# A change to a kernel

A Trainium2 kernel in raw Bass. Each change is traced through the code before it is run; then its result is given, and at the end why.

## The inputs

From the reference program:

~~~python
kernel_name = 'mk_conv_seq_d2_conv_nchw128_4f1c5e'
~~~

The reference program's inputs, by name, type and shape:

~~~text
x: float32 [4, 128, 64, 64]
L0_conv_norm_w: float32 [128]
L0_conv_norm_b: float32 [128]
L0_conv_qkv_w: float32 [384, 128]
L0_conv_qkv_b: float32 [384]
L0_conv_proj_w: float32 [128, 128]
L0_conv_proj_b: float32 [128]
L1_conv_w1: float32 [128, 128, 3, 3]
L1_conv_g1: float32 [128]
L1_conv_b1: float32 [128]
L1_conv_w_off: float32 [18, 128, 3, 3]
L1_conv_b_off: float32 [18]
L1_conv_w2: float32 [128, 128, 3, 3]
L1_conv_g2: float32 [128]
L1_conv_b2: float32 [128]
~~~

## The kernel

This version passes the check below. Parts that the changes do not touch are left out, as marked.

~~~python
import math
import concourse.bass as bass
from concourse import mybir
from contextlib import ExitStack
F32 = mybir.dt.float32
F16 = mybir.dt.float16
I32 = mybir.dt.int32
ALU = mybir.AluOpType
ACT = mybir.ActivationFunctionType
AX = mybir.AxisListType
B, C, HH, WW = 4, 128, 64, 64
N = HH * WW
NG_SIZE = C // 32
EPS = 1e-5
NCH = N // 512
QT = N // 128
CH = 1024
CPT = N // CH
CPI = QT * CPT
KT = CH // 128
DT = (7, 7, 7, 7)
VW = 130
# ... lines 23 to 25 left out
TAPS = 9
NOFF = 2 * TAPS
OPEN = 64
TW = 4
GROUPS = B * N // 128
GPI = N // 128
HALF = 16
NHALF = GROUPS // HALF
WR = TW + 2 + 2 * 2
WC = 12
KW = WR * WC
# ... lines 37 to 40 left out
SLOTS = WW // TW + 2
PITCH = TW * SLOTS
GUARD = 64
IMG_ROWS = HH + 2
ROWS = 448
# ... lines 46 to 51 stand in the diff
V_NW, V_NB, V_BQ, V_BK, V_BV, V_BP, V_G1, V_B1, V_G2, V_B2, V_BO = range(W_VEC, W_VEC + 11)
W_A = W_VEC + 11
W_OFF = W_A
W_1 = W_OFF + TAPS * NOFF
W_2 = W_1 + TAPS * C
W_ALL = W_2 + TAPS * C
# ... lines 58 to 62 left out
K_LO = K_JC + TAPS * WC
# ... lines 64 to 66 left out
K_SEL = K_CB + 3
K_ALL = K_SEL + NOFF
# ... lines 69 to 72 left out
def build(nc, x, weights, consts, out):
    x1_dram = nc.dram_tensor("x1_scratch", [B, C, N], F32, kind="Internal").ap()
    xt_dram = nc.dram_tensor("xt_scratch", [ROWS * PITCH, 2 * C], F16, kind="Internal").ap()
# ... lines 76 to 79 left out
    with ctx:
        def sem(name):
            return ctx.enter_context(nc.semaphore(name))
        def sb_in(scope, name, shape, dt):
            return scope.enter_context(nc.sbuf_tensor(name, shape, dt))
        WF = sb_in(ctx, "weights_f32", [128, W_ALL], F32)
        WH = sb_in(ctx, "weights_hi", [128, H_ALL], F16)
        WL = sb_in(ctx, "weights_lo", [128, H_ALL], F16)
        CN = sb_in(ctx, "constants", [128, K_LO], F32)
        OW = sb_in(ctx, "offset_w", [128, 2, TAPS, 32], F16)
        SM = sb_in(ctx, "small", [128, 64], F32)
        CNT = sb_in(ctx, "pass_counts", [1, 3], I32)
        WG = sb_in(ctx, "conv1_w", [128, 2, 4, 3, C], F16)
        WGh, WGl = WG[:, 0], WG[:, 1]
        ident = CN[:, K_ID:K_ID + 128]
        l0 = ExitStack()
# ... lines 96 to 107 stand in the diff
        PTh = [sb_in(l0, f"probsT_hi{j}", [128, KT - d, 128], F16) for j, d in enumerate(DT)]
        PTl = [sb_in(l0, f"probsT_lo{j}", [128, KT - d, 128], F16) for j, d in enumerate(DT)]
        ACC = sb_in(l0, "values_sum", [128, 2, VW], F32)
        ON = sb_in(l0, "attn_rows", [128, 128], F32)
        RC = sb_in(l0, "sum_inverse", [128, 2, 1], F32)
        XR = sb_in(l0, "x_residual", [128, 2, 128], F32)
        XO = sb_in(l0, "x1_out", [128, 2, 128], F32)
        NM = sb_in(l0, "neg_max", [128, 2, CPT], F32)
# ... lines 116 to 124 stand in the diff
        CL = sb_in(l1, "late_constants", [128, K_ALL - K_LO], F32)
# ... lines 126 to 160 stand in the diff
        FX = [WF[:, W_A:W_A + PIECE], WF[:, W_A + PIECE:W_A + 2 * PIECE], wg[:, 0:2 * PIECE].bitcast(F32), xs.bitcast(F32), XT[:, :], XM[:, :]]
        for k in range(NBUF - 1):
            xw = XW[:, k, :, :].rearrange("p t c -> p (t c)").bitcast(F32)
            FX += [xw[:, 0:PIECE], xw[:, PIECE:2 * PIECE]]
        FX += [ss[:, 0:PIECE], ss[:, PIECE:2 * PIECE]]
        xw = XW[:, NBUF - 1, :, :].rearrange("p t c -> p (t c)").bitcast(F32)
        FX += [xw[:, 0:PIECE], xw[:, PIECE:2 * PIECE]]
        l1.close()
        PS = ctx.enter_context(nc.psum_tensor("psum", [128, 8, 512], F32))
# ... lines 170 to 181 left out
        s_pz = sem("pool_cleared")
# ... lines 183 to 185 left out
        s_xo = [sem(f"x1_stored{i}") for i in range(2)]
        s_xc = [sem(f"rows_loaded{i}") for i in range(4)]
        s_xs = [sem(f"xt_stored{i}") for i in range(2)]
        s_ld = [sem(f"windows_loaded{i}") for i in range(NBUF)]
# ... lines 190 to 194 left out
        names = dict(
# ... lines 196 to 207 left out
            l1="bn_steps", l1p="bn_rstd", fg="flag_steps", fz="z_cleared", fr="final_sum", fa="final_relu")
        s = {k: sem(v) for k, v in names.items()}
        def after(eng, key, count):
            eng.wait_ge(s[key], count + OPEN)
        def stored(eng, slot_sem, n):
            eng.wait_ge(slot_sem, n * 16 + OPEN)
# ... lines 214 to 224 left out
        def _(sp):
# ... lines 226 to 230 left out
            sp.dma_start(WF[:, W_A:W_ALL], weights[:, W_A:W_ALL]).then_inc(s_wb, 16)
            sp.wait_ge(s_open, 1)
            def x1_store(g):
# ... lines 234 to 239 stand in the diff
                    for j in range(CPT):
                        U = b * CPI + t * CPT + j
                        sp.wait_ge(s["pl"], U + 1 + OPEN)
                        sp.wait_ge(s["av"], U - 3 + OPEN)
# ... lines 244 to 246 left out
                        if j == 3 and nb < B:
                            sp.wait_ge(s["hl"], nb * NCH + OPEN)
                            sp.dma_start(XIN[:, :], x[nb]).then_inc(s_x, 16)
                        if j == 0:
                            sp.wait_ge(s["x1"], T_ - 1 + OPEN)
# ... lines 252 to 273 stand in the diff
                for rb in range(NCH):
                    after(sp, "xe", b * NCH + (rb + 1))
                    for r in range(TW):
                        slot = (b * IMG_ROWS + (GUARD + 8 * rb)) * PITCH + (1 + r * SLOTS)
                        dst = bass.AP(xt_dram.tensor, slot * (2 * C), [[PITCH * 2 * C, 8], [2 * C, WW // TW], [1, 2 * C]])
                        sp.dma_start(dst, XS[:, rb % 2, r, :]).then_inc(s_xs[rb % 2], 16)
# ... lines 280 to 282 left out
            with sp.Fori(0, ry) as iy_:
                iy = sp.snap(iy_, min_val=0, max_val=SY - 1)
                with sp.Fori(0, rx) as ix_:
# ... lines 286 to 288 left out
                    def windows(b, i):
# ... lines 290 to 292 left out
                        for a in range(WC // TW):
                            src = bass.AP(xt_dram.tensor, (slot + a) * (2 * C),
                                          [[PITCH * 2 * C, WR], [SLOTS * 2 * C, TW], [1, WW // TW * 2 * C]])
                            sp.dma_start(XW[WR * TW * a:WR * TW * a + WR * TW, i % NBUF, :, :], src).then_inc(s_ld[i % NBUF], 16)
# ... lines 297 to 315 left out
            for i in range(4 * B):
# ... lines 317 to 325 left out
                sp.dma_start(FX[i], x1_dram[i // 4, :, PIECE * (i % 4):PIECE * (i % 4) + PIECE]).then_inc(s_fx[i // 4], 16)
# ... lines 327 to 331 left out
        def _(po):
            po.memset(SM[:, 0:1], -0.5).then_inc(s_pz, 1)
            po.memset(SM[:, 1:2], 1.0).then_inc(s_pz, 1)
            for k in s:
                po.sem_inc(s[k], OPEN)
            for k in s_xo + s_xs + s_tr:
# ... lines 338 to 344 stand in the diff
            after(po, "gn", GN_STEPS)
            for c in range(NCH):
# ... lines 347 to 349 left out
            woff = WF[:, W_OFF:W_1].rearrange("p (k o) -> p k o", k=TAPS)
            po.tensor_scalar(OW[:, 0, :, 0:NOFF], woff, 1.0, None, ALU.mult).then_inc(s_wc, 1)
            po.tensor_scalar(WH[:, H_2:H_ALL], WF[:, W_2:W_ALL], 1.0, None, ALU.mult).then_inc(s_wc, 1)
            po.wait_ge(s_wc, 2)
            po.tensor_tensor(OW[:, 1, :, 0:NOFF], woff, OW[:, 0, :, 0:NOFF], ALU.subtract).then_inc(s_wc, 1)
            po.tensor_tensor(WL[:, H_2:H_ALL], WF[:, W_2:W_ALL], WH[:, H_2:H_ALL], ALU.subtract).then_inc(s_wc, 1)
            po.wait_ge(s_wc, 4)
            def unit(b, t, par, j, scores, late2, late4, final, phase):
                if scores:
                    U = b * CPI + t * CPT + j
                    after(po, "ph", U + 1)
                    po.tensor_tensor(PH[j][:, 1, :], P[:, j, 0:128 * DT[j]], PH[j][:, 0, :], ALU.subtract).then_inc(s["pl"], 1)
# ... lines 362 to 364 left out
            def extra(b, t, j, phase):
                if phase == T_GROUP and j == 1:
# ... lines 367 to 372 stand in the diff
                half = WF[:, 0:3 * C].rearrange("p (d c) -> p d c", d=3)
                after(po, "wg", k)
# ... lines 375 to 384 left out
                elif k == 5:
                    op = po.tensor_tensor(new[:, 2], half, g[:, :, 1], ALU.subtract)
                elif k < 10:
                    op = po.tensor_scalar(WGh[:, k - 6], new[:, k - 7] if k > 6 else g[:, :, 0], 1.0, None, ALU.mult)
# ... lines 389 to 403 stand in the diff
                after(po, "clo", n - 3)
                xc = XC[:, rb % 4, :, :]
                ends = [xc[:, :, k:k + WW].rearrange("p r (i e) -> p e r i", e=2) for k in (0, 1, 2)]
# ... lines 407 to 413 stand in the diff
                po.memset(t[:, 0, :], 0.0)
                po.memset(t[:, HH + 1, :], 0.0)
                po.memset(t[:, 1:HH + 1, 0:1], 0.0)
                po.memset(t[:, 1:HH + 1, WW + 1:WW + 2], 0.0).then_inc(s_pz, 1)
            after(po, "l1", L1_VAR1)
            po.tensor_tensor(SM[:, 12:13], SM[:, 11:12], SM[:, 0:1], ALU.pow).then_inc(s["l1p"], 1)
            def first_distances(k):
# ... lines 421 to 424 left out
                if k < 4:
                    j = CN[:, K_JR:K_JC].rearrange("p (k j) -> p k j", k=TAPS)[:, None, :, :].to_broadcast([128, 4, TAPS, WR])
                    d = OFF[:, gs, 0:TAPS][:, :, :, None].to_broadcast([128, 4, TAPS, WR])
                    ins = po.tensor_tensor(HX[:, 0, gs, :, :], j, d, ALU.subtract)
                else:
                    j = CN[:, K_JC:K_LO].rearrange("p (k j) -> p k j", k=TAPS)[:, None, :, :].to_broadcast([128, 4, TAPS, WC])
                    d = OFF[:, gs, TAPS:NOFF][:, :, :, None].to_broadcast([128, 4, TAPS, WC])
                    ins = po.tensor_tensor(HY[:, 0, gs, :, :], j, d, ALU.subtract)
# ... lines 433 to 439 left out
            def distances(hid, q0, hb, which):
                if which == 0:
                    after(po, "pr", hid * HALF - HALF)
                    po.tensor_tensor(HX[:, hb, :, :, :],
                                     CN[:, K_JR:K_JC].rearrange("p (k j) -> p k j", k=TAPS)[:, None, :, :].to_broadcast([128, HALF, TAPS, WR]),
                                     OFF[:, bass.ds(q0, HALF), 0:TAPS][:, :, :, None].to_broadcast([128, HALF, TAPS, WR]),
                                     ALU.subtract).then_inc(s["hd"], 1)
                else:
                    po.tensor_tensor(HY[:, hb, :, :, :],
                                     CN[:, K_JC:K_LO].rearrange("p (k j) -> p k j", k=TAPS)[:, None, :, :].to_broadcast([128, HALF, TAPS, WC]),
                                     OFF[:, bass.ds(q0, HALF), TAPS:NOFF][:, :, :, None].to_broadcast([128, HALF, TAPS, WC]),
                                     ALU.subtract).then_inc(s["hd"], 1)
            def interp(q, hb, g):
                after(po, "tt", q * 3 - 3)
                for a in range(WC // TW):
                    last = po.tensor_tensor(SS[:, g % 2, :, WR * TW * a:WR * TW * a + WR * TW].rearrange("p k (j x) -> p k j x", j=WR),
                                            HX[:, hb, g, :, :, None].to_broadcast([128, TAPS, WR, TW]),
                                            HY[:, hb, g, :, None, TW * a:TW * a + TW].to_broadcast([128, TAPS, WR, TW]), ALU.mult)
                last.then_inc(s["pr"], 1)
# ... lines 459 to 482 left out
        def _(act):
            act.wait_ge(s_set, 2)
            act.activation(WH[:, 0:H_2], WF[:, 0:H_2], ACT.Copy).then_inc(s_wh, 1)
            def unit(b, t, par, j, scores, late2, late4, final, phase):
                U = b * CPI + t * CPT + j
                T_ = b * QT + t
                if final and j == 0:
                    after(act, "rc", T_ - 1)
                    after(act, "ft", T_ - 2)
                    act.activation(ON[:, :], ACC[:, par, 0:128], ACT.Copy, scale=RC[:, par, :]).then_inc(s["on"], 1)
# ... lines 493 to 496 left out
                if late2:
# ... lines 498 to 500 left out
                    act.activation(PTh[k][:, :, :].rearrange("p m q -> p (m q)"), PS[:, 4 + j % 2, 0:CH - 128 * DT[k]],
                                   ACT.Copy).then_inc(s["hi"], 1)
                if scores:
# ... lines 504 to 507 left out
                    act.activation(P[:, j, :], sc, ACT.Exp, bias=NB[:, par, j:j + 1]).then_inc(s["exp"], 1)
                    after(act, "exp", U + 1)
                    act.wait_ge(s_tr[j], T_ * 16 + OPEN)
                    act.activation(PH[j][:, 0, :], P[:, j, 0:128 * DT[j]], ACT.Copy).then_inc(s["ph"], 1)
                    if j == 3:
                        after(act, "nm", T_ + 1)
                        after(act, "oc", U - 7)
                        act.activation(AL[:, par, :], NM[:, par, :], ACT.Exp, scale=-1.0, bias=NMF[:, par, :]).then_inc(s["al"], 1)
            def h_hi(b, c):
                if c == 0 and b:
                    after(act, "qkv", b * (3 * NCH))
                after(act, "h32", b * NCH + (c + 1))
                act.activation(HNh[:, 512 * c:512 * c + 512], XIN[:, 512 * c:512 * c + 512], ACT.Copy).then_inc(s["hh"], 1)
# ... lines 521 to 530 stand in the diff
                if u % 2 == 0 and u // 2 < NCH:
                    h_hi(0, u // 2)
                if u >= 3:
                    qkv_hi(0, *FIRST[u - 3], (u - 3) % 8)
# ... lines 535 to 555 stand in the diff
            with act.Fori(1, B) as b:
                conv1_image(b, False)
            for m in range(B * NCH - 3, B * NCH):
                conv1_copy(m, m % NCH)
            after(act, "l1", L1_AB1)
            after(act, "ye", B * NCH)
            def h1_staged(m, par):
                after(act, "xt", m + 1)
                act.wait_ge(s_xs[par], (m - par) * 32 + OPEN)
                src = PS[:, 4 + par, :].rearrange("p (t c) -> p t c", c=C)
                act.activation(XS[:, par, :, 0:C], src, ACT.Copy).then_inc(s["xth"], 1)
            def offset_rows(m, par):
                after(act, "of", m + 1)
                after(act, "ot", m - 1)
                for y in range(2):
                    band = slice(256 * y, 256 * y + 256)
                    dst = OE[:, par, band].rearrange("p (t r x) -> p t r x", r=TW, x=TW)
                    src = PS[:, par, band].rearrange("p (r t x) -> p t r x", r=TW, x=TW)
                    last = act.activation(dst, src, ACT.Identity, bias=vec(V_BO))
                last.then_inc(s["oe"], 1)
# ... lines 576 to 579 left out
            def hats(hid, hb, step):
                shift = SM[:, 32 + step % 2:33 + step % 2]
                dst = (HX, HY)[step % 2][:, hb, :, :, :]
                if step < 2:
                    after(act, "hd", hid * 2 + (step + 1))
                    act.activation(dst, dst, ACT.Abs, bias=shift).then_inc(s["hb"], 1)
                else:
                    after(act, "hb", hid * 2 + (step - 1))
                    act.activation(dst, dst, ACT.Relu, scale=-1.0, bias=1.0).then_inc(s["hx"], 1)
# ... lines 589 to 593 left out
            def offset_image(b, rbs, first, hoist=False):
                for rb in rbs:
                    n = b * NCH + rb
                    if rb < NCH:
# ... lines 598 to 600 left out
                        act.activation(HT[:, rb % 4, :], ys, ACT.Relu, scale=SM[:, 13:14], bias=SM[:, 15:16]).then_inc(s["hA"], 1)
# ... lines 602 to 614 left out
            def interp_hi(q, g, i):
# ... lines 616 to 619 left out
                dst = STh[0:KW, g % 2, :, 3 * i:3 * i + 3, :].rearrange("p t k x -> p k t x")
                act.activation(dst, src, ACT.Copy).then_inc(s["th"], 1)
            def sampled(q, g, i):
# ... lines 623 to 627 left out
                dst = SOh[:, g % 2, :, 16 * t0:16 * (t0 + nt)].rearrange("p k (t x) -> p t k x", x=16)
# ... lines 629 to 659 left out
        def _(ve):
# ... lines 661 to 668 left out
            def unit(b, t, par, j, scores, late2, late4, final, phase):
# ... lines 670 to 713 left out
            def gn_stats(b, c):
# ... lines 715 to 723 left out
            def gn_channel(b):
# ... lines 725 to 730 left out
                ve.bn_aggr(SM[:, 4:6], ST6[:, :, :].rearrange("p a b -> p (a b)")).then_inc(s["gn"], 1 if b == 0 else 2)
                after(ve, "gn", g0 + 2)
                ve.scalar_tensor_tensor(SM[:, 5:6], SM[:, 4:5], SM[:, 4:5], SM[:, 5:6], ALU.mult, ALU.add).then_inc(s["gn"], 1)
            def gn_group(b, gbank):
# ... lines 735 to 738 left out
                ve.scalar_tensor_tensor(SM[:, 6:7], SM[:, 9:10], SM[:, 9:10], SM[:, 10:11], ALU.mult, ALU.subtract).then_inc(s["gn"], 1)
                after(ve, "gn", g0 + 5)
                ve.tensor_scalar(SM[:, 7:8], SM[:, 6:7], -1.0, EPS, ALU.mult, ALU.add).then_inc(s["gn"], 1)
            def gn_affine(b):
# ... lines 743 to 748 left out
                ve.tensor_tensor(SM[:, 18:19], vec(V_NB), SM[:, 17:18], ALU.subtract).then_inc(s["gn"], 1)
# ... lines 750 to 753 left out
            def h_lo(b, c):
                after(ve, "hh", b * NCH + (c + 1))
                sl = slice(512 * c, 512 * c + 512)
                ve.tensor_tensor(HNl[:, sl], XIN[:, sl], HNh[:, sl], ALU.subtract).then_inc(s["hl"], 1)
# ... lines 758 to 765 left out
            link(ve.tensor_tensor(WL[:, 0:H_2], WF[:, 0:H_2], WH[:, 0:H_2], ALU.subtract))
            ve.tensor_tensor(SM[:, 3:4], PS[:, 7, 0:1], vec(V_BP), ALU.add).then_inc(s_ws, 1)
            ve.wait_ge(s_ws, 1)
            gn_affine(0)
# ... lines 770 to 782 stand in the diff
                    h_lo(0, u // 2)
                if u >= 3:
                    qkv_lo(0, *FIRST[u - 3], (u - 3) % 8)
            def extra(b, t, j, phase):
                if phase == T_STATS and j == 0:
                    gn_chunk(b + 1, t - T_STATS)
                if phase == T_GROUP and j == 0:
                    gn_channel(b + 1)
                if phase == T_GROUP and j == 1:
                    gn_group(b + 1, 4)
                if phase == T_GROUP and j == 2:
                    gn_affine(b + 1)
                if phase == T_H and j == 1:
# ... lines 796 to 806 stand in the diff
                ve.tensor_tensor(EO[:, rb % 2, 0, :], m2, S1[:, rb % 2, :], ALU.add).then_inc(s["eo"], 1)
                ve.tensor_tensor(EO[:, rb % 2, 1, :], S1[:, rb % 2, :], m2, ALU.subtract).then_inc(s["eo"], 1)
            def conv1_y(m, rb):
                after(ve, "eo", 2 * m + 2)
                y = Y[:, :, :].rearrange("p b n -> p (b n)")[:, bass.ds(m * 512, 512)].rearrange("p (r i e) -> p e r i", i=WW // 2, e=2)
                m03 = PS[:, 2 * (rb % 4), :].rearrange("p (e r i) -> p e r i", e=2, i=WW // 2)
                eo = EO[:, rb % 2, :, :].rearrange("p e (r i) -> p e r i", i=WW // 2)
# ... lines 814 to 816 left out
                bs = BS[:, bass.ds(m, 1), :].rearrange("p a n -> p (a n)")
                ve.bn_stats(bs, Y[:, :, :].rearrange("p b n -> p (b n)")[:, bass.ds(m * 512, 512)]).then_inc(s["bs"], 1)
# ... lines 819 to 825 stand in the diff
                    if rb >= 4 or not first:
                        conv1_stats(n - 4)
            conv1_image(0, True)
            with ve.Fori(1, B) as b:
# ... lines 830 to 836 left out
            def l1(ins):
                lstep[0] += 1
                ins.then_inc(s["l1"], 1)
# ... lines 840 to 853 left out
            def offset_finish(b, step):
                f0 = b * FIN
                od = OFF[:, bass.ds(b * GPI, GPI), :]
                if step == 0:
                    after(ve, "ocp", b * NCH + NCH)
                    ins = ve.tensor_tensor(od, od, low, ALU.max)
                elif step == 1:
                    after(ve, "fin", f0 + 1)
                    ins = ve.tensor_tensor(od, od, HIGH[:, :, :], ALU.min)
# ... lines 863 to 866 left out
            def h1_split(b, rbs, first):
                for rb in rbs:
                    n = b * NCH + rb
                    if rb < NCH:
# ... lines 871 to 874 left out
                        ve.tensor_copy(PDh[w], ht).then_inc(s["dsh"], 1)
                        after(ve, "dsh", n + 1)
                        ve.tensor_tensor(PDl[w], ht, PDh[w], ALU.subtract).then_inc(s["hp"], 1)
# ... lines 878 to 897 left out
            def interp_lo(q, g, i):
                after(ve, "th", q * 3 + (i + 1))
                src = PS[0:KW, i, 0:384].rearrange("p (k t x) -> p k t x", k=3, t=8)
                hi = STh[0:KW, g % 2, :, 3 * i:3 * i + 3, :].rearrange("p t k x -> p k t x")
                lo = STl[0:KW, g % 2, :, 3 * i:3 * i + 3, :].rearrange("p t k x -> p k t x")
                ve.tensor_tensor(lo, src, hi, ALU.subtract).then_inc(s["tl"], 1)
            def sampled_lo(q, g, i):
# ... lines 905 to 907 left out
                hi = SOh[:, g % 2, :, 16 * t0:16 * (t0 + nt)].rearrange("p k (t x) -> p t k x", x=16)
                lo = SOl[:, g % 2, :, 16 * t0:16 * (t0 + nt)].rearrange("p k (t x) -> p t k x", x=16)
# ... lines 910 to 916 left out
            with ve.Fori(0, passes) as n:
                def flag(step):
# ... lines 919 to 923 left out
                    else:
                        ins = ve.scalar_tensor_tensor(CNT[0:1, :], CL[0:1, K_CA - K_LO:K_CB - K_LO], SM[0:1, 30:31],
# ... lines 926 to 928 left out
                def z_stats(h, c):
                    after(ve, "z", n * GROUPS + h * HALF + (4 * c + 4))
                    bs = BS[:, bass.ds(h * 4 + c, 1), :].rearrange("p a n -> p (a n)")
                    ve.bn_stats(bs, yflat[:, bass.ds(h * (HALF * 128) + c * 512, 512)]).then_inc(s["bs"], 1)
# ... lines 933 to 967 left out
        def _(pe):
            def three(dst, lh, ll, rh, rl, start, stop):
                pe.matmul(dst, lh, rh, start=start, stop=False)
                pe.matmul(dst, lh, rl, start=False, stop=False)
                return pe.matmul(dst, ll, rh, start=False, stop=stop)
            pe.wait_ge(s_w, 16)
            pe.matmul(PS[:, 7, 0:1], WF[:, W_PROJ:W_PROJ + C], vec(V_BV), start=True, stop=True).then_inc(s_bp, 1)
            pe.matmul(PS[:, 6, 0:C], WF[:, 2 * C:3 * C], WF[:, W_PROJ:W_PROJ + C], start=True, stop=True).then_inc(s_bp, 1)
            pe.wait_ge(s_k, 16)
            def scores_of(b, U, t, j):
                after(pe, "exp", U - 1)
                qs = bass.ds(t * 128, 128)
# ... lines 980 to 986 stand in the diff
                after(pe, "lo", U - 1)
                for m in range(DT[j], KT):
                    at = 128 * (m - DT[j])
                    last = pe.transpose(PS[:, bank, at:at + 128], P[:, j, 128 * m:128 * m + 128], ident)
                last.then_inc(s["T"], 1)
            def values(p, U, T_, j):
                after(pe, "lo", U + 1)
                after(pe, "oc", U - 1)
                for n in range(KT):
                    m = (n + DT[j]) % KT
                    if m == 0:
                        pe.wait_ge(s_tr[j], T_ * 16 + (16 + OPEN))
# ... lines 999 to 1007 stand in the diff
                T_ = b * QT + t
                if scores:
                    if phase == 0 and j == 0:
                        after(pe, "evl", (b + 1) * (3 * NCH) if b else len(FIRST))
                    if b == 0 and phase == T_STATS and j == 0:
                        after(pe, "evl", 3 * NCH)
# ... lines 1014 to 1039 left out
            def group_means(b, bank):
                after(pe, "gn", b * GN_STEPS + 3)
                pe.matmul(PS[:, bank, 0:2], CN[:, K_GRP:K_GRP + 128], SM[:, 4:6], start=True, stop=True).then_inc(s["gp"], 1)
            def qkv(b, c, kind, bank):
# ... lines 1044 to 1046 left out
                if kind < 2:
                    w = slice(kind * C, kind * C + C)
                    last = three(PS[:, bank, :], WH[:, w], WL[:, w], HNh[:, cs], HNl[:, cs], True, True)
                else:
                    w = slice(2 * C, 3 * C)
                    for i in range(4):
                        m = slice(512 * c + 128 * i, 512 * c + 128 * i + 128)
                        last = three(PS[:, bank, 128 * i:128 * i + 128], HNh[:, m], HNl[:, m], WH[:, w], WL[:, w], True, True)
                last.then_inc(s["qkv"], 1)
# ... lines 1056 to 1058 left out
            for u in range(len(FIRST)):
                if u >= 8:
                    after(pe, "evl", u - 7)
                qkv(0, *FIRST[u], u % 8)
            def extra(b, t, j, phase):
                if phase == T_GROUP and j == 1:
                    after(pe, "x1", b * QT + (t - 1))
# ... lines 1066 to 1072 stand in the diff
                    after(pe, "clo", b * NCH + min(rb + 2, NCH))
                    after(pe, "ye", b * NCH + (rb - 3))
                    for v in (2, 3, 0, 1):
                        dst = PS[:, 2 * (rb % 4) + v // 2, 256 * (v % 2):256 * (v % 2) + 256]
                        for dx in range(3):
                            wh, wl = WGh[:, v, dx, :], WGl[:, v, dx, :]
                            rows = slice(8 * rb + dx, 8 * rb + dx + 8)
                            vh, vl = (t[:, v, rows, :].rearrange("p r i -> p (r i)") for t in (VH, VL))
                            last = three(dst, wh, wl, vh, vl, dx == 0, dx == 2)
                    last.then_inc(s["cv"], 1)
            after(pe, "ye", B * NCH)
            after(pe, "bs", B * NCH)
            pe.wait_ge(s_pz, 10)
            pe.wait_ge(s_wc, 4)
            pe.wait_ge(s_kl, 16)
            def offset_image(b, rbs, first):
                for rb in rbs:
                    n = b * NCH + rb
                    if rb < NCH:
                        after(pe, "hA", n + 1)
                        after(pe, "xe", n - 1)
                        for r in range(TW):
                            src = HT[:, rb % 4, :].rearrange("p (i r) -> p r i", r=TW)[:, r, :]
                            last = pe.transpose(PS[:, 4 + rb % 2, 128 * r:128 * r + 128], src, ident)
                        last.then_inc(s["xt"], 1)
                        after(pe, "hp", b * NCH + min(rb + 2, NCH))
                        after(pe, "oe", n - 1)
                        for i in range(3 * TAPS):
# ... lines 1101 to 1104 left out
                            dst = PS[g:g + 32, rb % 2, :].rearrange("p (r w) -> p r w", w=WW)
                            last = pe.matmul(dst, OW[:, int(term == 1), k, :], (PDh, PDh, PDl)[term][win], start=i < 4,
                                             stop=i >= 3 * TAPS - 4, tile_position=(0, g))
                        last.then_inc(s["of"], 1)
                    if rb >= 2 or not first:
                        after(pe, "oe", n - 1)
                        after(pe, "ocp", n - 3)
                        for t in range(4):
                            tt = slice(128 * t, 128 * t + 128)
                            last = pe.matmul(PS[:, 2 + rb % 2, NOFF * t:NOFF * t + NOFF], OE[:, rb % 2, tt], CL[:, K_SEL - K_LO:K_ALL - K_LO], start=True, stop=True)
                        last.then_inc(s["ot"], 1)
# ... lines 1116 to 1119 left out
            def interp_transposes(q, g):
                after(pe, "pr", q + 1)
                for i in range(3):
                    after(pe, "tl", q * 3 + (i - 2))
                    for k in range(3):
                        last = pe.transpose(PS[0:KW, i, 128 * k:128 * k + 128], SS[:, g % 2, 3 * i + k, :], ident)
                    last.then_inc(s["tt"], 1)
            def sample(q, g, i):
# ... lines 1128 to 1131 left out
                for t in range(t0, t0 + nt):
                    xw = XW[0:KW, (g // 2) % NBUF, 8 * (g % 2) + t, :]
                    sh = STh[0:KW, g % 2, t, :, :].rearrange("p k x -> p (k x)")
                    sl = STl[0:KW, g % 2, t, :, :].rearrange("p k x -> p (k x)")
                    last = three(PS[:, 3 + i, 144 * (t - t0):144 * (t - t0) + 144], xw[:, 0:C], xw[:, C:2 * C], sh, sl, True, True)
                last.then_inc(s["mm"], 1)
            def conv2(q, g, dx):
# ... lines 1139 to 1141 left out
                for k in range(3 * dx, 3 * dx + 3):
                    w = slice(H_2 + k * C, H_2 + k * C + C)
                    last = three(PS[:, 6 + g % 2, 0:128], WH[:, w], WL[:, w], SOh[:, g % 2, k, :], SOl[:, g % 2, k, :], k == 0, k == TAPS - 1)
# ... lines 1145 to 1150 left out
            with pe.Fori(0, passes) as n:
                def eight_tiles(h, gs, first):
                    hid = n * (GROUPS // 8) + h
                    for g in gs:
# ... lines 1155 to 1157 left out
                        for i in range(3):
                            if g <= 8 and (g or not first):
                                p = (g - 1) % 8
                                if i == 0 and p % 2 == 0:
                                    pe.wait_ge(s_ld[(p // 2) % NBUF], (hid + 1) * 48)
# ... lines 1163 to 1174 left out
    return FIRST.index((c, kind)) if (c, kind) in FIRST else len(FIRST) + c - 1
def schedule(eng, unit, extra):
    def tile(b, t, par, phase):
        for j in range(CPT):
            first, past = b == 0 and phase == 0, phase is None
            scores = not past
            late2 = not (first and j < 2) if not past else t == QT and j < 2
            late4 = not first if not past else t == QT
            final = not (b == 0 and phase in (0, 1))
            if scores or late2 or late4 or j < 2:
                unit(b, t, par, j, scores, late2, late4, final, phase)
            extra(b, t, j, phase)
    def tiles(b, t0, t1, phase):
        with eng.Fori(t0 // 2, t1 // 2) as i:
            for par in range(2):
                tile(b, i * 2 + par, par, phase)
    for b in range(B):
        for t in (0, 1):
            tile(b, t, t, t)
        if b + 1 < B:
            tiles(b, T_STATS, T_GROUP, T_STATS)
            tile(b, T_GROUP, 0, T_GROUP)
            tile(b, T_GROUP + 1, 1, -1)
            for t in range(T_H, T_QKV):
                tile(b, t, t % 2, T_H)
            for t in range(T_QKV, T_REST):
# ... lines 1201 to 1209 stand in the diff
    from concourse.bass_utils import run_bass_kernel_spmd as run
    a = {k: np.asarray(v) for k, v in inputs.items()}
    def taps(w):
        return w.reshape(w.shape[0], C, TAPS).transpose(1, 2, 0).reshape(C, -1)
    cols = [a["L0_conv_norm_w"], a["L0_conv_norm_b"], *a["L0_conv_qkv_b"].reshape(3, C), a["L0_conv_proj_b"],
            a["L1_conv_g1"], a["L1_conv_b1"], a["L1_conv_g2"], a["L1_conv_b2"], np.pad(a["L1_conv_b_off"], (0, C - NOFF))]
# ... lines 1216 to 1244 left out
~~~

## The check

Each version is built for the chip and then run in the instruction-level simulator with its race detector on. The run must end, and the outputs must be finite and agree with the reference within bounds. A version can fail by a data race, a semaphore race, a deadlock, NaN or inf, wrong values, a read of memory that it has not written, or a refusal by the build. The simulator fills memory that was never written with NaN and refuses most reads of bytes that still belong to an earlier tile.

## Change 1, to the kernel above

~~~diff
--- before.py
+++ after.py
@@ -46,6 +46,8 @@
 ZREP = ROWS * PITCH * 2 * C // (128 * 768)
 NBUF = 4
 PIECE = 1024
+EARLY = 3
+T_CONV, LAST = QT - 4, 99
 SECT = ((0, 3), (3, 3), (6, 2))
 W_QKV, W_PROJ = 0, 3 * C
 W_VEC = W_PROJ + C
@@ -96,12 +98,14 @@
         XIN = sb_in(l0, "x_image", [128, N], F32)
         HNh = sb_in(l0, "h_hi", [128, N], F16)
         HNl = sb_in(l0, "h_lo", [128, N], F16)
-        Qh = sb_in(l0, "q_hi", [128, 2, N], F16)
-        Ql = sb_in(l0, "q_lo", [128, 2, N], F16)
-        Kh = sb_in(l0, "k_hi", [128, 2, N], F16)
-        Kl = sb_in(l0, "k_lo", [128, 2, N], F16)
-        Vh = sb_in(l0, "vT_hi", [128, 2, N // 128, VW], F16)
-        Vl = sb_in(l0, "vT_lo", [128, 2, N // 128, 128], F16)
+        Qh, Ql, Kh, Kl, Vh, Vl = [], [], [], [], [], []
+        for p in range(2):
+            for t, name in ((Qh, "q_hi"), (Ql, "q_lo"), (Kh, "k_hi"), (Kl, "k_lo")):
+                t.append(sb_in(l0, f"{name}{p}", [128, N], F16))
+            Vh.append(sb_in(l0, f"vT_hi{p}", [128, N // 128, VW], F16))
+            Vl.append(sb_in(l0, f"vT_lo{p}", [128, N // 128, 128], F16))
+            if p == 0:
+                ST6 = sb_in(l0, "gn_stats", [128, NCH, 6], F32)
         P = sb_in(l0, "probs", [128, CPT, CH], F32)
         PH = [sb_in(l0, f"probs_split{j}", [128, 2, 128 * d], F16) for j, d in enumerate(DT)]
         PDT = [sb_in(l0, f"probsT_dma{j}", [128, 2, d, 128], F16) for j, d in enumerate(DT)]
@@ -116,9 +120,38 @@
         NB = sb_in(l0, "exp_bias", [128, 2, CPT], F32)
         NMF = sb_in(l0, "neg_max_row", [128, 2, 1], F32)
         AL = sb_in(l0, "chunk_factor", [128, 2, CPT], F32)
-        ST6 = sb_in(l0, "gn_stats", [128, NCH, 6], F32)
         l0.close()
         l1 = ExitStack()
+        l1a = ExitStack()
+        XC = sb_in(l1a, "x1_rows", [128, 4, 8, WW + 2], F32)
+        S1 = sb_in(l1a, "conv1_copy", [128, 2, 256], F32)
+        EO = sb_in(l1a, "conv1_pair", [128, 2, 2, 256], F32)
+        l1a.close()
+        l1b = ExitStack()
+        HT = sb_in(l1b, "h1_rows", [128, 4, 512], F32)
+        OE = sb_in(l1b, "offset_rows", [128, 2, 512], F32)
+        HIGH = sb_in(l1b, "offset_high", [128, GPI, NOFF], F32)
+        PDh = sb_in(l1b, "padded_hi", [128, HH + 2, WW + 2], F16)
+        PDl = sb_in(l1b, "padded_lo", [128, HH + 2, WW + 2], F16)
+        l1c = ExitStack()
+        VF = sb_in(l1c, "conv1_in", [128, 4, 4, 8, WW // 2], F32)
+        VH = sb_in(l1c, "conv1_in_hi", [128, 4, HH + 2, WW // 2], F16)
+        VL = sb_in(l1c, "conv1_in_lo", [128, 4, HH + 2, WW // 2], F16)
+        l1c.close()
+        l1b.close()
+        l1d = ExitStack()
+        SS = sb_in(l1d, "interp", [128, 2, TAPS, KW], F32)
+        STh = sb_in(l1d, "interpT_hi", [128, 2, 8, TAPS, 16], F16)
+        STl = sb_in(l1d, "interpT_lo", [128, 2, 8, TAPS, 16], F16)
+        SOh = sb_in(l1d, "sampled_hi", [128, 2, TAPS, 128], F16)
+        SOl = sb_in(l1d, "sampled_lo", [128, 2, TAPS, 128], F16)
+        XM = sb_in(l1d, "x1_piece_middle", [128, PIECE], F32)
+        l1d.close()
+        sb_in(l1, "earlier_stages", [128, 8004], F32)
+        XW = sb_in(l1, "xt_windows", [128, NBUF, WW // TW, 2 * C], F16)
+        HX = sb_in(l1, "row_hats", [128, 2, HALF, TAPS, WR], F32)
+        HY = sb_in(l1, "col_hats", [128, 2, HALF, TAPS, WC], F32)
+        XT = sb_in(l1, "x1_piece_top", [128, PIECE], F32)
         Y = sb_in(l1, "y1_then_z", [128, B, N], F32)
         OFF = sb_in(l1, "offsets", [128, B * 32, NOFF], F32)
         BS = sb_in(l1, "bn_stats", [128, B * NCH, 6], F32)
@@ -126,35 +159,6 @@
         XS = sb_in(l1, "xt_stage", [128, 2, 4, 2 * C], F16)
         ZT = sb_in(l1, "zeros_f16", [128, 768], F16)
         FLR = sb_in(l1, "largest_row", [1, 128], F32)
-        l1a = ExitStack()
-        PDh = sb_in(l1a, "padded_hi", [128, HH + 2, WW + 2], F16)
-        PDl = sb_in(l1a, "padded_lo", [128, HH + 2, WW + 2], F16)
-        l1e = ExitStack()
-        XC = sb_in(l1e, "x1_rows", [128, 4, 8, WW + 2], F32)
-        VF = sb_in(l1e, "conv1_in", [128, 4, 4, 8, WW // 2], F32)
-        VH = sb_in(l1e, "conv1_in_hi", [128, 4, HH + 2, WW // 2], F16)
-        VL = sb_in(l1e, "conv1_in_lo", [128, 4, HH + 2, WW // 2], F16)
-        S1 = sb_in(l1e, "conv1_copy", [128, 2, 256], F32)
-        EO = sb_in(l1e, "conv1_pair", [128, 2, 2, 256], F32)
-        l1e.close()
-        l1d = ExitStack()
-        HT = sb_in(l1d, "h1_rows", [128, 4, 512], F32)
-        OE = sb_in(l1d, "offset_rows", [128, 2, 512], F32)
-        HIGH = sb_in(l1d, "offset_high", [128, GPI, NOFF], F32)
-        XW = sb_in(l1d, "xt_windows", [128, NBUF, WW // TW, 2 * C], F16)
-        HX = sb_in(l1d, "row_hats", [128, 2, HALF, TAPS, WR], F32)
-        HY = sb_in(l1d, "col_hats", [128, 2, HALF, TAPS, WC], F32)
-        XT = sb_in(l1d, "x1_piece_top", [128, PIECE], F32)
-        l1d.close()
-        l1a.close()
-        l1b = ExitStack()
-        SS = sb_in(l1b, "interp", [128, 2, TAPS, KW], F32)
-        STh = sb_in(l1b, "interpT_hi", [128, 2, 8, TAPS, 16], F16)
-        STl = sb_in(l1b, "interpT_lo", [128, 2, 8, TAPS, 16], F16)
-        SOh = sb_in(l1b, "sampled_hi", [128, 2, TAPS, 128], F16)
-        SOl = sb_in(l1b, "sampled_lo", [128, 2, TAPS, 128], F16)
-        XM = sb_in(l1b, "x1_piece_middle", [128, PIECE], F32)
-        l1b.close()
         wg = WG[:, :, :, :, :].rearrange("p a v d c -> p (a v d c)")
         xs = XS[:, :, :, :].rearrange("p a r c -> p (a r c)")
         ss = SS[:, :, :, :].rearrange("p a k w -> p (a k w)")
@@ -234,6 +238,9 @@
                 b, t = divmod(g, QT)
                 sp.wait_ge(s["x1"], g + 1 + OPEN)
                 sp.dma_start(x1_dram[b, :, 128 * t:128 * t + 128], XO[:, t % 2, :]).then_inc(s_xo[t % 2], 16)
+            def rows_load(b, rb):
+                rows = x1_dram[b, :, 512 * rb:512 * rb + 512].rearrange("c (r w) -> c r w", w=WW)
+                sp.dma_start(XC[:, rb % 4, :, 1:WW + 1], rows).then_inc(s_xc[rb % 4], 16)
             for b in range(B):
                 for t in range(QT):
                     T_ = b * QT + t
@@ -252,22 +259,28 @@
                             sp.dma_start(XR[:, t % 2, :], x[b, :, 128 * t:128 * t + 128]).then_inc(s_xr[t % 2], 16)
                         if j == 3 and T_ >= 2:
                             x1_store(T_ - 2)
+                        if b == B - 1 and t == T_CONV + 1:
+                            if j == 0:
+                                sp.wait_ge(s_pz, 5)
+                            rows_load(0, j)
             for t in (B * QT - 2, B * QT - 1):
                 x1_store(t)
-            for par in range(2):
-                sp.wait_ge(s_xo[par], B * QT // 2 * 16 + OPEN)
-            sp.wait_ge(s_pz, 5)
             zeros = xt_dram.rearrange("(p a b) c -> p a (b c)", p=128, b=3)
-            with sp.Fori(0, B) as b:
+            def conv1_rows(b, first):
                 for rb in range(NCH):
-                    after(sp, "vf", b * NCH + (rb - 3))
-                    rows = x1_dram[b, :, 512 * rb:512 * rb + 512].rearrange("c (r w) -> c r w", w=WW)
-                    sp.dma_start(XC[:, rb % 4, :, 1:WW + 1], rows).then_inc(s_xc[rb % 4], 16)
+                    if not first or rb >= 4:
+                        after(sp, "vf", b * NCH + (rb - 3))
+                        rows_load(b, rb)
                     if rb < 7:
                         if rb == 0:
                             sp.wait_ge(s_pz, 8)
                         zs = bass.ds(b * (ZREP // 4) + rb * (ZREP // 28), ZREP // 28)
                         sp.dma_start(zeros[:, zs, :], ZT[:, None, :].to_broadcast([128, ZREP // 28, 768])).then_inc(s_zf, 16)
+            conv1_rows(0, True)
+            for par in range(2):
+                sp.wait_ge(s_xo[par], B * QT // 2 * 16 + OPEN)
+            with sp.Fori(1, B) as b:
+                conv1_rows(b, False)
             sp.dma_start(CL[:, :], consts[:, K_LO:K_ALL]).then_inc(s_kl, 16)
             sp.wait_ge(s_zf, 16 * 28)
             for b in range(B):
@@ -338,7 +351,8 @@
                 po.sem_inc(k, OPEN)
             po.sem_inc(s_open, 1)
             po.memset(OW[:, :, :, :], 0.0).then_inc(s_pz, 1)
-            po.memset(Vh[:, :, :, 128:129], 1.0).then_inc(s_pz, 1)
+            po.memset(Vh[0][:, :, 128:129], 1.0)
+            po.memset(Vh[1][:, :, 128:129], 1.0).then_inc(s_pz, 1)
             po.wait_ge(s_pz, 4)
             after(po, "gn", 6)
             po.tensor_tensor(SM[:, 8:9], SM[:, 7:8], SM[:, 0:1], ALU.pow).then_inc(s["rs"], 1)
@@ -367,6 +381,17 @@
                     rstd(b + 1)
                 if b == 0 and phase == T_H and (t - T_H) * CPT + j < 14:
                     conv1_weights((t - T_H) * CPT + j)
+                if phase == LAST and t == T_CONV and j == 0:
+                    clear_borders()
+                if phase == LAST and t > T_CONV and j == 3:
+                    conv1_in(0, t - T_CONV - 1)
+            def clear_borders():
+                po.memset(XC[:, :, :, 0:1], 0.0)
+                po.memset(XC[:, :, :, WW + 1:WW + 2], 0.0).then_inc(s_pz, 1)
+                for t in (VH, VL):
+                    po.memset(t[:, :, 0, :], 0.0)
+                    po.memset(t[:, :, HH + 1, :], 0.0).then_inc(s_pz, 1)
+                po.wait_ge(s_pz, 5)
             def conv1_weights(k):
                 g = WF[:, W_1:W_2].rearrange("p (d y c) -> p d y c", d=3, y=3)
                 new = WF[:, W_2:W_2 + TAPS * C].rearrange("p (n d c) -> p n d c", n=3, d=3)
@@ -389,15 +414,6 @@
                 elif k < 14:
                     op = po.tensor_tensor(WGl[:, k - 10], new[:, k - 11] if k > 10 else g[:, :, 0], WGh[:, k - 10], ALU.subtract)
                 op.then_inc(s["wg"], 1)
-            schedule(po, unit, extra)
-            after(po, "x1", B * QT)
-            po.memset(XC[:, :, :, 0:1], 0.0)
-            po.memset(XC[:, :, :, WW + 1:WW + 2], 0.0).then_inc(s_pz, 1)
-            for t in (VH, VL):
-                po.memset(t[:, :, 0, :], 0.0)
-                po.memset(t[:, :, HH + 1, :], 0.0).then_inc(s_pz, 1)
-            po.memset(ZT[:, :], 0.0).then_inc(s_pz, 1)
-            po.wait_ge(s_pz, 5)
             def conv1_in(b, rb):
                 n = b * NCH + rb
                 po.wait_ge(s_xc[rb % 4], (b * 2 + (rb // 4 + 1)) * 16)
@@ -407,7 +423,12 @@
                 po.tensor_tensor(VF[:, rb % 4, 0:2, :, :], ends[0], ends[2], ALU.subtract)
                 po.tensor_tensor(VF[:, rb % 4, 2, :, :], ends[1][:, 0], ends[1][:, 1], ALU.add)
                 po.tensor_tensor(VF[:, rb % 4, 3, :, :], ends[1][:, 1], ends[1][:, 0], ALU.subtract).then_inc(s["vf"], 1)
-            with po.Fori(0, B) as b:
+            schedule(po, unit, extra)
+            after(po, "x1", B * QT)
+            po.memset(ZT[:, :], 0.0).then_inc(s_pz, 1)
+            for rb in range(EARLY, NCH):
+                conv1_in(0, rb)
+            with po.Fori(1, B) as b:
                 for rb in range(NCH):
                     conv1_in(b, rb)
             for t in (PDh, PDl):
@@ -521,10 +542,10 @@
             def qkv_hi(b, c, kind, bank):
                 after(act, "qkv", order(b, c, kind) + 1)
                 if kind == 2:
-                    act.activation(Vh[:, b % 2, 4 * c:4 * c + 4, 0:128], PS[:, bank, :].rearrange("p (m o) -> p m o", m=4),
+                    act.activation(Vh[b % 2][:, 4 * c:4 * c + 4, 0:128], PS[:, bank, :].rearrange("p (m o) -> p m o", m=4),
                                    ACT.Copy).then_inc(s["evh"], 1)
                 else:
-                    dst = (Qh, Kh)[kind][:, b % 2, 512 * c:512 * c + 512]
+                    dst = (Qh, Kh)[kind][b % 2][:, 512 * c:512 * c + 512]
                     bias = SM[:, 2:3] if kind == 0 else vec(V_BK)
                     act.activation(dst, PS[:, bank, :], ACT.Identity, bias=bias).then_inc(s["evh"], 1)
             for u in range(len(FIRST) + 3):
@@ -535,21 +556,24 @@
             def extra(b, t, j, phase):
                 if phase == T_H and j == 1:
                     h_hi(b + 1, t - T_H)
-            schedule(act, unit, extra)
-            after(act, "x1", B * QT)
-            act.wait_ge(s_pz, 7)
+                if phase == LAST and t > T_CONV + 1 and j == 0:
+                    conv1_hi(0, t - T_CONV - 2)
             def conv1_hi(b, rb):
                 n = b * NCH + rb
                 after(act, "vf", n + 1)
                 after(act, "cv", b * NCH + (min(rb + 2, NCH) - NCH))
                 act.activation(VH[:, :, 1 + 8 * rb:9 + 8 * rb, :], VF[:, rb % 4, :, :, :], ACT.Copy).then_inc(s["chi"], 1)
+            schedule(act, unit, extra)
+            after(act, "x1", B * QT)
+            act.wait_ge(s_pz, 7)
             def conv1_copy(m, rb):
                 after(act, "cv", m + 1)
                 after(act, "eo", 2 * m - 2)
                 act.activation(S1[:, rb % 2, :], PS[:, 2 * (rb % 4) + 1, 0:256], ACT.Copy).then_inc(s["m1"], 1)
             def conv1_image(b, first):
                 for rb in range(NCH):
-                    conv1_hi(b, rb)
+                    if rb >= EARLY or not first:
+                        conv1_hi(b, rb)
                     if rb >= 3 or not first:
                         conv1_copy(b * NCH + (rb - 3), (rb - 3) % NCH)
             conv1_image(0, True)
@@ -770,13 +794,13 @@
             def qkv_lo(b, c, kind, bank):
                 after(ve, "evh", order(b, c, kind) + 1)
                 if kind == 2:
-                    ve.tensor_tensor(Vl[:, b % 2, 4 * c:4 * c + 4, :], PS[:, bank, :].rearrange("p (m o) -> p m o", m=4),
-                                     Vh[:, b % 2, 4 * c:4 * c + 4, 0:128], ALU.subtract).then_inc(s["evl"], 1)
+                    ve.tensor_tensor(Vl[b % 2][:, 4 * c:4 * c + 4, :], PS[:, bank, :].rearrange("p (m o) -> p m o", m=4),
+                                     Vh[b % 2][:, 4 * c:4 * c + 4, 0:128], ALU.subtract).then_inc(s["evl"], 1)
                 else:
                     hi, lo = ((Qh, Ql), (Kh, Kl))[kind]
                     sl = slice(512 * c, 512 * c + 512)
                     bias = SM[:, 2:3] if kind == 0 else vec(V_BK)
-                    ve.scalar_tensor_tensor(lo[:, b % 2, sl], PS[:, bank, :], bias, hi[:, b % 2, sl],
+                    ve.scalar_tensor_tensor(lo[b % 2][:, sl], PS[:, bank, :], bias, hi[b % 2][:, sl],
                                             ALU.add, ALU.subtract).then_inc(s["evl"], 1)
             for u in range(len(FIRST) + 3):
                 if u % 2 == 0 and u // 2 < NCH:
@@ -796,11 +820,13 @@
                     h_affine(b + 1, t - T_H)
                 if phase == T_H and j == 2:
                     h_lo(b + 1, t - T_H)
-            schedule(ve, unit, extra)
+                if phase == LAST and t > T_CONV + 1 and j == 2:
+                    conv1_lo(0, t - T_CONV - 2)
             def conv1_lo(b, rb):
                 after(ve, "chi", b * NCH + (rb + 1))
                 rows = slice(1 + 8 * rb, 9 + 8 * rb)
                 ve.tensor_tensor(VL[:, :, rows, :], VF[:, rb % 4, :, :, :], VH[:, :, rows, :], ALU.subtract).then_inc(s["clo"], 1)
+            schedule(ve, unit, extra)
             def conv1_pair(m, rb):
                 after(ve, "m1", m + 1)
                 m2 = PS[:, 2 * (rb % 4) + 1, 256:512]
@@ -819,7 +845,8 @@
             def conv1_image(b, first):
                 for rb in range(NCH):
                     n = b * NCH + rb
-                    conv1_lo(b, rb)
+                    if rb >= EARLY or not first:
+                        conv1_lo(b, rb)
                     if rb >= 3 or not first:
                         conv1_pair(n - 3, (rb - 3) % NCH)
                         conv1_y(n - 3, (rb - 3) % NCH)
@@ -980,7 +1007,7 @@
                 p = b % 2
                 for e in range(2):
                     ks = slice(CH * j + 512 * e, CH * j + 512 * e + 512)
-                    last = three(PS[:, 2 * (j % 2) + e, :], Qh[:, p, qs], Ql[:, p, qs], Kh[:, p, ks], Kl[:, p, ks], True, True)
+                    last = three(PS[:, 2 * (j % 2) + e, :], Qh[p][:, qs], Ql[p][:, qs], Kh[p][:, ks], Kl[p][:, ks], True, True)
                 last.then_inc(s["S"], 1)
             def transposes(U, j, bank):
                 after(pe, "exp", U + 1)
@@ -999,9 +1026,9 @@
                     th, tl = (PTh[j][:, m - DT[j], :], PTl[j][:, m - DT[j], :]) if m >= DT[j] else (PDT[j][:, 0, m, :], PDT[j][:, 1, m, :])
                     v = 8 * j + m
                     dst = PS[:, 6 + j % 2, 0:129]
-                    pe.matmul(dst, th, Vh[:, p, v, 0:129], start=n == 0, stop=False)
-                    pe.matmul(dst[:, 0:128], th, Vl[:, p, v, :], start=False, stop=False)
-                    last = pe.matmul(dst, tl, Vh[:, p, v, 0:129], start=False, stop=n == KT - 1)
+                    pe.matmul(dst, th, Vh[p][:, v, 0:129], start=n == 0, stop=False)
+                    pe.matmul(dst[:, 0:128], th, Vl[p][:, v, :], start=False, stop=False)
+                    last = pe.matmul(dst, tl, Vh[p][:, v, 0:129], start=False, stop=n == KT - 1)
                 last.then_inc(s["av"], 1)
             def unit(b, t, par, j, scores, late2, late4, final, phase):
                 U = b * CPI + t * CPT + j
@@ -1066,7 +1093,6 @@
                     group_means(b + 1, 4)
                     after(pe, "gn", (b + 1) * GN_STEPS + 4)
             schedule(pe, unit, extra)
-            after(pe, "x1", B * QT)
             after(pe, "wg", 14)
             with repeat(pe, 0, B) as b:
                 for rb in range(NCH):
@@ -1201,9 +1227,14 @@
                 tile(b, t, t % 2, T_QKV)
             tiles(b, T_REST, QT, T_REST)
         else:
-            tiles(b, 2, QT, -1)
+            tiles(b, 2, T_CONV, -1)
+            for t in range(T_CONV, QT):
+                tile(b, t, t % 2, LAST)
     for t in (QT, QT + 1):
         tile(B - 1, t, t % 2, None)
+        if t == QT:
+            extra(B - 1, t, 0, LAST)
+            extra(B - 1, t, 2, LAST)
 def kernel(**inputs):
     import numpy as np
     import concourse.bacc as bacc
~~~

### Trace

**Step 1. The hunks in order.**
1. New constants: `EARLY = 3`, `T_CONV = QT - 4` = 28, `LAST = 99`.
2. Q, K and V become one tensor per parity. `ST6` moves between parity 0 and parity 1.
3. The l1 tensors are laid out again: l1a, l1b with l1c inside, l1d, the filler `earlier_stages`, then `XW` to `XT`, then `Y` onward. The old scopes go.
4. sp gains `rows_load`. Four loads of image 0 move into tile 29 of the last image, and the `s_xo` wait moves behind `conv1_rows(0, True)`.
5. po: two memsets of `Vh`. `clear_borders` runs at tile 28 and `conv1_in(0, 0..2)` at tiles 29 to 31. The `ZT` memset stays after x1.
6. act and ve: new `Vh`/`Qh` indexing; `conv1_hi` and `conv1_lo` of rows 0 to 2 move into tiles 30, 31 and QT.
7. PE: new indexing; `after(pe, "x1", B * QT)` is removed.
8. `schedule`: the last four tiles are unrolled with phase LAST, with two extra calls after tile QT.

**Step 2. Which dead bytes do the early tensors take?** Offsets in bytes per partition from the common base.
l0: XIN 0–16384, HNh –24576, HNl –32768, Qh0 –40960, Ql0 –49152, Kh0 –57344, Kl0 –65536, Vh0 (8320) –73856, Vl0 –82048, ST6 (192) –82240, then Qh1.
l1: XC (4·8·66·4 = 8448), S1 –10496, EO –14592. In l1b: HT –8192, OE –12288, HIGH –14592, PDh (8712) –23304, PDl –32016, VF (16384) –48400, VH (16896) –65296, VL –82192.
VL ends 48 bytes short of Qh1. If each start were rounded to 32 bytes, the two PD tensors would add 24 each and VL would end at 82240 exactly. Parity 1, which image 3 uses, is untouched under either rounding.

**Step 3. Total space.** The new l1 is 32016 + XW 32768 + HX 11520 + HY 13824 + XT 4096 = 94224, then Y to FLR. The old one was Y to FLR, then 17424 + 76800 = 94224. The sums are equal, and l0 keeps its size, so space does not grow. The filler is 8004·4 = 32016, exactly the end of PDl unrounded. With rounding, PDl would pass XW's start by 8 bytes; XW loads stand in the pass loops, behind the offset stage, so that would cost nothing.

**Step 4. Who last used parity 0, and is Pool ordered behind it?** The readers are PE scores and values of image 2, the latter spilling into tiles 0 and 1 of image 3. `clear_borders` follows po's unit at tile 28, j = 0, U = 496, which did `after(po, "ph", U + 1)`. ph 497 follows exp, which follows the PE's scores, and matmuls complete in program order as the Trainium skill's TensorE page says. XIN, HNh, HNl and ST6 served image 3's norm and qkv inside image 2. `after(pe, "evl", (b + 1) * (3 * NCH) ...)` at phase 0 puts all of that before image 3's scores. Ordered.

**Step 5. The pz counts.** SM 1 and 2, OW 3, Vh 4, XC 5, VH 6, VL 7, ZT 8, PD 9 and 10. sp waits 5 before the loads and 8 before zeros; PE waits 10. All are reachable. act's wait for 7 now stands after its early `conv1_hi`. Does PE then read VH and VL row 0 unordered? PE needs clo 2, from ve's lo(1), from chi 2, from vf 2, and vf 2 is raised by a Pool instruction issued after those memsets. Each Q7 core runs its own share in order, and completion needs all eight, so vf 2 covers the border memsets. act's interior rows 1+8rb onward never touch row 0 or 65.

**Step 6. The early trips by hand.** sp at t = 29 loads rb = j for j = 0..3, after pl 501 (issued by po behind `clear_borders`) and pz 5. po: t = 29, 30, 31 at j = 3 give `conv1_in` 0, 1, 2 with s_xc at 16 each. act: t = 30, 31, 32 at j = 0 give hi 0, 1, 2. ve: the same tiles at j = 2 give lo 0, 1, 2. The call `extra(B - 1, t, 0, LAST)` at QT serves act, and the call with 2 serves ve. po has no j = 3 call there, matching `range(EARLY, NCH)`. The remaining loops of po, act and ve start at 3 and sp's loads at 4, so nothing is skipped or doubled.

Can this stall? act at U = 504 waits vf 1, from po at U = 503, from load 0, issued by sp at U = 500 behind av 497 and x1 of an older tile. None needs act past 504. act's cv target at rb = 0 is 2 − 8 = −6, +64, already met.

**Step 7. DRAM reads without the `s_xo` wait.** Early loads read image 0 of `x1_dram`, stored three images earlier. XO has two slots, so a later x1 needs the earlier store finished; that wait sits in ve's omitted unit lines. sp itself waits `s["x1"], T_ - 1` at tile 29. Rows 4 to 7 are equally old. Images 1 to 3 still come after the full `s_xo` wait. Loads 4 to 7 wait vf 1 to 4, so each s_xc slot has one load in flight.

**Step 8. The removed PE wait.** Conv1 writes banks 2·(rb%4) and the next one. rb = 0 (clo 2) takes banks 0 and 1; rb = 1 (clo 3) takes 2 and 3. Those held scores, whose readers precede exp, and PE waited on exp in `transposes`. rb = 2 takes 4 and 5, where a final transpose may still be read by ve for the last x1. The group code waits x1 before writing bank 4, which fits that placement; the final's own lines are left out. rb = 2 needs clo 4, from ve's lo(3), from chi 4, which act issues after `after(act, "x1", B * QT)`. So bank 4 is free, and rb = 3 (banks 6 and 7) needs clo 5, later still. The wait had a replacement for every bank except 0–3, which need none.

**Step 9. Y, BS and ZT over live attention data.** Y at 94224–159760 covers parity 1, P and most of PH. The first `conv1_y` needs eo, m1, then act's copy behind x1, and cv, behind all PE attention. ZT follows po's x1 wait. XO lies near 181208, while ZT starts at 173840 plus CL's size. CL's size is left out; only above roughly 5.8 KB would ZT reach XO, and its visible entries are tens of floats.

**Step 10. New overlaps after conv1.** HT and OE cover XC, S1 and EO, but act waits ye for all 32 blocks first. HIGH now covers EO; its writer is left out, though Pool passes `L1_VAR1` and ve owns EO. PD is disjoint from XC and VF, so Pool's clearing is safe. HX and HY over VH and VL need finished offsets. SS, ST and SO over HT, OE, HIGH and PD stand in the pass loops, whose trip count appears to come from the finished offsets; the lines are left out.

**Step 11. Forecast.** No printed line yields a fault. The riskiest new access is PE's conv1 into banks 4 and 5 without the x1 wait; it is closed by clo 4 through `after(act, "x1", B * QT)`. Remaining doubt lies in the unseen final transpose bank and HIGH's writer. A pass is expected.

Verdict before the run: it passes the check (chance of passing: 82 in 100).

### Result

The version failed with a data race.

~~~text
RaceCondition: Single-core race (core 0)
WRITE(xt_windows) without proper synchronization with prior op READ(padded_lo) which is PE instruction #18836, but this WRITE is only synchronized with PE instructions through #18815. The current op is SDMA packets on HWDGE queue of SP (qSPDynamicHW) engines 0,1,2,3,4,5,6,7,8,9 (#967 on engine 0).
Prior Instruction I-33732 :  PE Matmult out=[dt.float32@psum_set+512:[[4096, 32], [1, 512]]] in=[dt.float16@padded_lo_set+3828:[[4356, 128], [66, 8], [1, 64]], dt.float16@offset_w_set+192:[[576, 128], [1, 32]]] start_tensor_calc=False stop_tensor_calc=False tile_size=(128, 32) tile_position=(0, 0) 
Current Instruction I-2492 :  SP DMACopy out=[dt.float16@xt_windows_set:[[16384, 40], [1, 4096]], R64[SP_bcreg0_lo:SP_bcreg0_hi]] in=[dt.float16@xt_scratch_set:R[SP_tmp_2490][[4608, 40], [1, 4096]], R64[SP_bcreg0_lo:SP_bcreg0_hi]] queue=qSPDynamicHW mode=Copy oob_is_err=True cce_op=AluOpType.bypass single_packet=False ant_dge_precooked=True  update:S[windows_loaded0]+=16
~~~

## Trying a fix

The SP load of `xt_windows` slot 0 (I-2492, signals `windows_loaded0`) is synchronized with PE only through #18815, but PE #18836 (I-33732) reads `padded_lo`. Its offset 3828 is 58·66, so it reads rows 58 to 65 and ends 8708 bytes into the tensor. Step 3 computed the 8-byte overlap with rounded starts, but wrongly called it harmless. `HIGH` ends at 14592. `PDh` takes 8736 bytes, so `PDl` covers 23328 to 32040. The added filler of 8004 floats is 32016 bytes, rounded to 32032, where `XW` starts. The read ends at 32036. A repair must place `XW` past `PDl`; waiting before the load would only serialize two stages meant to be disjoint. A filler of 8016 floats is 32064, `PDl`'s rounded end. Elsewhere, `XM` ends at 31168 and `VL` at 82240, where `Qh1` starts.

~~~diff
--- before.py
+++ after.py
@@ -148,5 +148,5 @@
         XM = sb_in(l1d, "x1_piece_middle", [128, PIECE], F32)
         l1d.close()
-        sb_in(l1, "earlier_stages", [128, 8004], F32)
+        sb_in(l1, "earlier_stages", [128, 8016], F32)
         XW = sb_in(l1, "xt_windows", [128, NBUF, WW // TW, 2 * C], F16)
         HX = sb_in(l1, "row_hats", [128, 2, HALF, TAPS, WR], F32)
~~~

`XW` now starts at 32064, past `PDl`'s last byte at 32040, so the load and the PE read share nothing. With rounding, the layout before the change also put `XW` at 17472 + 14592 = 32064, so `XW` and every later l1 tensor return to addresses that fitted. The total grows by 32 bytes over the failing version. The remaining risk is a later race, such as `HIGH` or the interpolation tensors, which the run may not have reached. Chance of passing: 90 in 100.

The patched version passed the check.

The run confirms that 12 more filler floats remove the race and that the shifted `XW` brings no new one; it does not test the `XM` and `VL` arithmetic by itself, and the patched version was not run on a chip. The patch cures the fault and gives up only 32 bytes. "A repair must place `XW` past `PDl`" is too strong: a load wait on PE's last offset matmul would also order them. The sentence that `XW` and every later l1 tensor return to their earlier addresses is also wrong: before the change `Y` to `FLR` came first, so `XW` lay 32064 bytes past their end. It is the rounded total that returns to its earlier value.

## Why change 1 failed

When two tensors share bytes, the first write of the later one to those bytes must be ordered after the completion of the last access to them through the earlier one, here a read. The rule comes from the message and from the Trainium skill's architecture page, which calls unsynchronised access to the same memory a real hazard. Before the change `l1a` still held `PDl` when `XW` was allocated, so the allocator kept them apart. After it the two share 8 bytes, and the load is not ordered after the PE read, so a chip could feed window data into the offset convolution (not run).

The trace in hindsight. Step 3 assumed that place in the program text means completed order across engines: "XW loads stand in the pass loops, behind the offset stage". The printed SP wait on that stage is `after(sp, "xe", b * NCH + (rb + 1))`, before the stores. PE raises `xt` before the matmuls that read `PDl`, so a wait fed by the transposes does not cover them. No printed SP wait names `of`, `oe` or `ocp`. Part of the SP code around the window loads is left out; that nothing there covers the read is known from the message, which gives PE #18815 as the last instruction the load is ordered after.

Step 10 leaned on the same unproved link, a trip count that "appears to come from the finished offsets", and kept `PDl` out of its list against `XW`. Step 11 then found no fault in the printed lines and named a PSUM access as the riskiest. Step 9 was loose, without harm here: `Y` from 94224 does not cover `Qh1` and the start of `Ql1`, which lie lower.

Step 3's equal totals also hold only without rounding: with it the old layout needs 17472 + 76800 = 94272 besides `Y` to `FLR`, the new one 32032 + 62208 = 94240. That 32-byte shortfall was itself a sign of the missing space, and the patched version restores 94272.

To carry over. When a nested allocation is replaced by a hand-sized filler, add up the stage it stands for with each tensor's start rounded; any overlap of even a few bytes between accesses issued by different engines must be removed, or closed by waits or explicit drains, direct or through other engines, that follow the completion of the last access to those bytes through the earlier tensor; the place of the code in the text does not do it across engines.
